# A change to a kernel

A Trainium2 kernel in raw Bass. Each change is traced through the code before it is run; then its result is given, and at the end why.

## The inputs

From the reference program:

~~~python
kernel_name = 'mk_adj_preln_d1_adj_r2_1b1718'
_drawn_inputs = setup_inputs
def setup_inputs(seed: int=0):
    np.random.seed(seed)
    _w = jnp.asarray
    def _rec_inputs():
        import jax
        import jax.numpy as jnp
        _gk = jax.random.key(seed)
        x = -0.0001538 + 1 * jax.random.normal(jax.random.fold_in(_gk, 1), (128, 128, 384), jnp.float32)
        _a = jax.random.bernoulli(jax.random.fold_in(_gk, 2), 0.125, (128, 128, 128))
        _a = jnp.logical_or(_a, jnp.swapaxes(_a, -1, -2))
        _a = jnp.logical_or(_a, jnp.eye(128, dtype=bool))
        adj = _a
        return (x, adj)
    x, adj = _rec_inputs()
    def _L0_gnn_setup():
        import jax, jax.numpy as jnp
        import numpy as np
        B, S, H = (4, 1024, 384)
        NUM_HEADS = 6
        HEAD_SIZE = H // NUM_HEADS
        NEG = -9000000000000000.0
        def _heads(x):
            b, s, _ = x.shape
            return x.reshape(b, s, NUM_HEADS, HEAD_SIZE).transpose(0, 2, 1, 3)
        key = jax.random.key(seed)
        ks = jax.random.split(key, 10)
        seq_inputs = jax.random.normal(ks[0], (B, S, H), dtype=jnp.float32)
        gm = jax.random.randint(ks[1], (B, S, S), 0, 2) > 0
        graph_mask = gm | jnp.eye(S, dtype=bool)[None]
        sc = 1.0 / np.sqrt(H)
        Wq = jax.random.normal(ks[2], (H, H), dtype=jnp.float32) * sc
        bq = jnp.zeros((H,), dtype=jnp.float32)
        Wk = jax.random.normal(ks[3], (H, H), dtype=jnp.float32) * sc
        bk = jnp.zeros((H,), dtype=jnp.float32)
        Wv = jax.random.normal(ks[4], (H, H), dtype=jnp.float32) * sc
        bv = jnp.zeros((H,), dtype=jnp.float32)
        Wf = jax.random.normal(ks[5], (H, H), dtype=jnp.float32) * sc
        bf = jnp.zeros((H,), dtype=jnp.float32)
        return {'seq_inputs': seq_inputs, 'Wq': Wq, 'bq': bq, 'Wk': Wk, 'bk': bk, 'Wv': Wv, 'bv': bv, 'Wf': Wf, 'bf': bf, 'graph_mask': graph_mask}
    _L0_gnn_all = _L0_gnn_setup()
    _L0_gnn_in = {k: v for k, v in _L0_gnn_all.items() if k in ('Wq', 'bq', 'Wk', 'bk', 'Wv', 'bv', 'Wf', 'bf')}
    del _L0_gnn_all
    return {'x': x, 'adj': adj, 'L0_gnn_Wq': _L0_gnn_in['Wq'], 'L0_gnn_bq': _L0_gnn_in['bq'], 'L0_gnn_Wk': _L0_gnn_in['Wk'], 'L0_gnn_bk': _L0_gnn_in['bk'], 'L0_gnn_Wv': _L0_gnn_in['Wv'], 'L0_gnn_bv': _L0_gnn_in['bv'], 'L0_gnn_Wf': _L0_gnn_in['Wf'], 'L0_gnn_bf': _L0_gnn_in['bf']}
def setup_inputs(seed=0):
    import zlib
    import numpy as np
    out = dict(_drawn_inputs(seed))
    spreads = {'L0_gnn_bq': (0.0, 0.8),
     'L0_gnn_bk': (0.0, 0.8),
     'L0_gnn_bv': (0.0, 0.1),
     'L0_gnn_bf': (0.0, 0.1)}
    factors = {}
    for name, (base, spread) in spreads.items():
        noise = np.random.default_rng([zlib.crc32(name.encode()), seed]).standard_normal(out[name].shape)
        drawn = base * np.exp(spread * noise) if base else spread * noise
        out[name] = jnp.asarray(drawn.astype(out[name].dtype))
    for name, factor in factors.items():
        out[name] = (out[name] * factor).astype(out[name].dtype)
    return out
~~~

## The kernel

This version passes the check below. Parts that the changes do not touch are left out, as marked.

~~~python
from contextlib import ExitStack
import concourse.bass as bass
from concourse import mybir
F32 = mybir.dt.float32
F16 = mybir.dt.float16
I32 = mybir.dt.int32
U8 = mybir.dt.uint8
ALU = mybir.AluOpType
ACT = mybir.ActivationFunctionType
AX = mybir.AxisListType
GRAPHS, NODES, FEAT = 128, 128, 384
HEADS, HEAD = 6, 64
PAIRS = HEADS // 2
KT = FEAT // 128
GROUP = 4
COLS = GROUP * NODES
DUOS = GRAPHS // 2
RING = 4
NEG = -9000000000000000.0
EPS = 1e-5
SCALE = 1.0 / HEAD ** 0.5
LOAD, STATS, NORM, TURN, AHEAD, VALUES = 7, 6, 5, 4, 2, 1
CONTEXT, LATE = 2, 3
EXPONENT = 0x7F800000
TOP = 16.0
TINY = 2.0 ** -100
FIRST, LOOP_END = 4, 56
ENDING = DUOS - 2
IN_PLACE = DUOS - RING
def graph_attention(nc, x, adj, Wq, bq, Wk, bk, Wv, bv, Wf, bf, out):
    ctx = ExitStack()
    with ctx:
        def sb(name, shape, dt=F32):
            return ctx.enter_context(nc.sbuf_tensor(name, shape, dt))
        def ps(name, shape):
            return ctx.enter_context(nc.psum_tensor(name, shape, F32))
        def sem(name):
            return ctx.enter_context(nc.semaphore(name))
# ... lines 39 to 83 left out
        parts = sb("parts", [128, 2, 2, 2, HEADS * NODES], F16)
        pt = sb("pt", [128, 2, 2, 2 * HEADS, NODES], F16)
        ct_hi = sb("ct_hi", [128, 2, 2, PAIRS, NODES], F16)
        ct_lo = sb("ct_lo", [128, 2, 2, PAIRS, NODES], F16)
        y = sb("y", [128, 2, FEAT])
        ps_s = ps("ps_s", [128, 2, 2, 512])
        ps_qk = [ps(f"ps_qk{i}", [128, COLS]) for i in range(2)]
        ps_m = ps("ps_m", [128, 2, 512])
# ... lines 92 to 128 left out
        masked = sem("masked")
# ... lines 130 to 132 left out
        probs_ready = sem("probs_ready")
        parts_hi = sem("parts_hi")
        parts_lo = sem("parts_lo")
        turned = [[sem(f"turned{b}{i}") for i in range(2)] for b in range(2)]
        ct_ps = sem("ct_ps")
        ct_hi_ready = sem("ct_hi_ready")
        ct_lo_ready = sem("ct_lo_ready")
        proj_ps = sem("proj_ps")
        xb_ready = sem("xb_ready")
        y_ready = sem("y_ready")
        stored = [sem(f"stored{i}") for i in range(2)]
        def valid(u):
            return not isinstance(u, int) or 0 <= u < DUOS
        def wait(eng, semaphore, value):
            if not isinstance(value, int) or value > 0:
                eng.wait_ge(semaphore, value)
        def slots(eng, slot, ending, weights=lambda t: None):
            for t in range(-LOAD, FIRST):
                weights(t)
                slot(t, t % RING)
            with eng.Fori(FIRST, LOOP_END - RING + 1, RING) as base:
                for i in range(RING):
                    slot(base + i, i)
            for t in range(LOOP_END, ENDING):
                slot(t, t % RING)
            ending()
        TILE = [(0, 0), (1, 0), (1, 1), (0, 1), (1, 2), (0, 2)]
# ... lines 160 to 164 left out
        def _(sp):
            def load_weight(n, w):
                sp.dma_start(w_raw[n][:, :, :], w.rearrange("(k p) n -> p k n", p=128)).then_inc(w_loaded[n], 16)
            def weights(t):
                if t == 2 - LOAD:
                    load_weight("q", Wq)
                    load_weight("k", Wk)
            def slot(t, k):
# ... lines 173 to 184 left out
                def store_first():
                    if valid(t - LATE):
                        wait(sp, y_ready, 2 * (t - LATE) + 1)
                        sp.dma_start(out_rows[:, bass.ds(2 * (t - LATE), 1), :].rearrange("n g f -> n (g f)"),
                                     y[:, 0, :]).then_inc(stored[0], 16)
# ... lines 190 to 198 left out
                def load_residual():
                    if valid(t):
                        if not static or t >= FIRST:
                            wait(sp, parts_lo, 2 * t - 1)
                        sp.dma_start(x_res[:, k, :, :], x_rows[:, bass.ds(2 * t, 2), :]).then_inc(xr_loaded[k], 16)
                def turn_first():
                    if valid(t - 1):
                        if static:
                            wait(sp, parts_lo, 2 * t - 1)
                        sp.dma_start_transpose(pt[:, (k - 1) % 2, 0, :, :], parts[:, (k - 1) % 2, 0, :, :].rearrange("p a n -> p (a n)")
                                               ).then_inc(turned[(k - 1) % 2][0], 16)
                def store_second():
                    if valid(t - LATE):
                        wait(sp, y_ready, 2 * (t - LATE) + 2)
                        sp.dma_start(out_rows[:, bass.ds(2 * (t - LATE) + 1, 1), :].rearrange("n g f -> n (g f)"),
                                     y[:, 1, :]).then_inc(stored[1], 16)
                def turn_second():
                    if valid(t - 1):
                        if static:
                            wait(sp, parts_lo, 2 * t)
                        sp.dma_start_transpose(pt[:, (k - 1) % 2, 1, :, :], parts[:, (k - 1) % 2, 1, :, :].rearrange("p a n -> p (a n)")
                                               ).then_inc(turned[(k - 1) % 2][1], 16)
                store_first()
                turn_h()
# ... lines 223 to 232 left out
                if k % 2 == 0 and valid(t + 2) and (not static or t >= -2):
                    at = 1 - k // 2
                    wait(sp, mask_ready, t)
                    sp.dma_start(adj_in[:, at, :, :], adj_rows[:, bass.ds(2 * t + GROUP, GROUP), :]
                                 ).then_inc(adj_loaded[at], 16)
            def ending():
                def load_residual(u):
                    wait(sp, y_ready, 2 * (u - RING) + 2)
                    sp.dma_start(x_res[:, u % RING, :, :], x_rows[:, 2 * u:2 * u + 2, :]).then_inc(xr_loaded[u % RING], 16)
                def turn(i, u):
                    wait(sp, parts_lo, 2 * u + 1 + i)
                    sp.dma_start_transpose(pt[:, u % 2, i, :, :], parts[:, u % 2, i, :, :].rearrange("p a n -> p (a n)")
                                           ).then_inc(turned[u % 2][i], 16)
                def store(i, u):
                    wait(sp, y_ready, 2 * u + 1 + i)
                    sp.dma_start(out_rows[:, 2 * u + i, :], x_res[:, u % RING, i, :] if u >= IN_PLACE else y[:, i, :]
                                 ).then_inc(stored[i], 16)
                load_residual(62)
                store(0, 59)
                turn(0, 61)
                store(1, 59)
                load_residual(63)
                turn(1, 61)
                turn(0, 62)
                turn(1, 62)
                store(0, 60)
# ... lines 259 to 265 left out
            for i in range(2):
                sp.wait_ge(stored[i], 16 * DUOS)
        @block.tensor
        def _(pe):
            mm = nc.tensor.matmul
            def split_product(psum, parts_a, parts_b, inc):
                todo = [(a, b, i) for i in range(KT) for a, b in ((0, 0), (0, 1), (1, 0))]
                for n, (a, b, i) in enumerate(todo):
                    last = mm(psum, parts_a[a](i), parts_b[b](i), start=n == 0, stop=n == len(todo) - 1)
                last.then_inc(*inc)
            def output_bias():
                pe.wait_ge(bv_ready, 1)
                pe.wait_ge(w_loaded["f"], 16)
                for i in range(KT):
                    last = mm(ps_s[:, 0, 0, 0:FEAT], bv_wide[:, i, :], w_raw["f"][:, i, :], start=i == 0, stop=i == KT - 1)
                last.then_inc(ob_ps, 1)
            def turn_bias():
                pe.wait_ge(b_loaded, 48)
                nc.tensor.transpose(ps_s[:, 1, 0, 0:3 * KT], bias_rows[:, :], ident[0:3 * KT, 0:3 * KT]).then_inc(bias_ps, 1)
            def turn_largest(c):
                pe.wait_ge(largest_ready, 2 * c + 1)
                nc.tensor.transpose(ps_s[0:2, c, 1, 0:128], largest[:, 2 * c:2 * c + 2], ident[:, :]).then_inc(largest_ps, 1)
            def spread_power(c):
                pe.wait_ge(diagonal_ready, c + 1)
                mm(ps_s[:, c, 1, 128:130], ones[0:2, :], diagonal[:, c, :], start=True, stop=True).then_inc(power_ps, 1)
            def weights(t):
                if t == -4:
                    turn_bias()
                    turn_largest(0)
                if t == -3:
                    spread_power(0)
            pe.wait_ge(pool_const, 6)
            def value_product(to, i, ku, inc):
                at = slice(i * NODES, (i + 1) * NODES)
                split_product(to, [lambda n: ht[:, ku // 2, ku % 2, n, at], lambda n: ht[:, ku // 2, ku % 2, KT + n, at]],
                              [lambda n: w_hi["v"][:, n, :], lambda n: w_lo["v"][:, n, :]], inc)
            def projection_product(to, i, b, inc):
                split_product(to, [lambda n: ct_hi[:, b, i, n, :], lambda n: ct_lo[:, b, i, n, :]],
                              [lambda n: w_hi["f"][:, n, :], lambda n: w_lo["f"][:, n, :]], inc)
            def score_products(i, group, cols):
                for pair in range(PAIRS):
                    for n, (a, b) in enumerate(((q_hi, k_hi), (q_hi, k_lo), (q_lo, k_hi))):
                        for odd in range(2):
                            rows = slice(odd * HEAD, (odd + 1) * HEAD)
                            last = mm(ps_s[:, i, odd, pair * NODES:(pair + 1) * NODES], a[rows, group, pair, cols],
                                      b[rows, group, pair, cols], start=n == 0, stop=n == 2)
                last.then_inc(scores_ps, 1)
            def context_products(to, i, ku):
                for pair in range(PAIRS):
                    at = slice(pair * NODES, (pair + 1) * NODES)
                    for n, (a, b) in enumerate(((v_hi, 0), (v_lo, 0), (v_hi, HEADS))):
                        for odd in range(2):
                            rows = slice(odd * HEAD, (odd + 1) * HEAD)
                            f = (2 * pair + odd) * HEAD
                            last = mm(to[rows, at], a[:, ku, i, f:f + HEAD],
                                      pt[:, ku % 2, i, b + odd * PAIRS + pair, :], start=n == 0, stop=n == 2)
                return last
            def slot(t, k):
# ... lines 324 to 365 left out
                def scores(i):
                    if not valid(t):
                        return
                    at = (k % 2) * 2 + i
                    cols = slice(at * NODES, (at + 1) * NODES)
                    wait(pe, masked, 2 * (t - 1) + 1 + i)
                    if i == 0 and k % 2 == 0:
                        wait(pe, qk_out, 3 * t + 6)
                    if static and t == 0 and i == 0:
                        wait(pe, ob_ready, 1)
                        wait(pe, unscale_ready, 3)
                    score_products(i, k // 2, cols)
                def context(i, u, ku):
                    if not valid(u):
                        return
                    wait(pe, turned[ku % 2][i], 8 * (u - ku % 2) + 16)
                    if i == 1:
                        wait(pe, v_ready, 2 * (t + VALUES) + 2)
                    else:
                        wait(pe, y_ready, 2 * (t - LATE) + 2)
                    last = context_products(ps_m[:, i, :], i, ku)
                    if i == 0:
                        last.then_inc(ct_ps, 1)
                if static and t == -1:
                    qk_tile(0)
# ... lines 391 to 409 left out
            def ending():
                def scores(i, u):
                    wait(pe, masked, 2 * (u - 1) + 1 + i)
                    if i == 0 and u == ENDING:
                        wait(pe, qk_out, 6 * DUOS // 2)
                    at = (u % 2) * 2 + i
                    score_products(i, u % RING // 2, slice(at * NODES, (at + 1) * NODES))
                def context(u):
                    for i in (1, 0):
                        wait(pe, turned[u % 2][i], 8 * (u - u % 2) + 16)
                        last = context_products(ps_qk[i] if u == 62 else ps_m[:, i, :], i, u % RING)
                        if i == 0:
                            last.then_inc(ct_ps, 1)
                scores(0, 62)
                scores(1, 62)
                wait(pe, ct_lo_ready, 60)
                projection_product(ps_m[:, 1, 0:FEAT], 0, 59 % 2, (proj_ps, 1))
                value_product(ps_m[:, 0, 0:FEAT], 0, 63 % RING, (v_ps, 1))
# ... lines 428 to 430 left out
                scores(1, 63)
                wait(pe, y_ready, 2 * 59 + 1)
                wait(pe, v_ready, 2 * 63 + 1)
                context(60)
                wait(pe, ct_lo_ready, 61)
                wait(pe, y_ready, 2 * 59 + 2)
                projection_product(ps_qk[0][:, 0:FEAT], 0, 60 % 2, (proj_ps, 1))
                wait(pe, v_ready, 2 * 63 + 2)
                projection_product(ps_qk[1][:, 0:FEAT], 1, 60 % 2, (proj_ps, 1))
                context(61)
                wait(pe, y_ready, 2 * 60 + 2)
                context(62)
                wait(pe, ct_lo_ready, 62)
                wait(pe, masked, 2 * 63 + 1)
                for i in range(2):
                    projection_product(ps_s[:, 0, i, 0:FEAT], i, 61 % 2, (proj_ps, 1))
                wait(pe, ct_lo_ready, 63)
                wait(pe, masked, 2 * 63 + 2)
                projection_product(ps_s[:, 1, 0, 0:FEAT], 0, 62 % 2, (proj_ps, 1))
                for i in range(2):
                    wait(pe, turned[1][i], 8 * 62 + 16)
                    context_products(ps_m[:, i, :], i, 63 % RING).then_inc(ct_ps, 1)
                    if i == 0:
                        projection_product(ps_s[:, 1, 1, 0:FEAT], 1, 62 % 2, (proj_ps, 1))
                for i in range(2):
                    wait(pe, ct_lo_ready, 64 + i)
                    wait(pe, y_ready, 2 * 61 + 1 + i)
                    projection_product(ps_s[:, 0, i, 0:FEAT], i, 63 % 2, (proj_ps, 1))
            slots(pe, slot, ending, weights)
        @block.scalar
        def _(act):
# ... lines 462 to 464 left out
            def upper_weight(n):
                i = "qkvf".index(n)
                act.wait_ge(scale_ready, i // 2 + 1)
                activation(w_hi[n][:, :, :], w_raw[n][:, :, :], ACT.Copy, scale=w_scale[:, i:i + 1]
                           ).then_inc(w_hi_ready, 1)
            def weights(t):
                if t == -3:
                    upper_weight("q")
                    upper_weight("k")
            def slot(t, k):
                static = isinstance(t, int)
                def qk_upper(i):
# ... lines 477 to 484 left out
                    activation((q_hi, k_hi)[which][:, 1 - k // 2, pair, :], ps_qk[(k + i) % 2][:, :], ACT.Identity,
                               bias=qk_bias[:, which, pair:pair + 1]).then_inc(qk_hi_ready, 1)
                def v_upper(i):
                    u = t + VALUES
                    if not valid(u):
                        return
                    wait(act, v_ps, 2 * u + 1 + i)
                    wait(act, ct_ps, u - RING + 1)
                    activation(v_hi[:, (k + VALUES) % RING, i, :], ps_m[:, i, 0:FEAT], ACT.Copy).then_inc(v_hi_ready, 1)
                def exponentials(i, odd, u=t - 1, b=(k - 1) % 2):
                    if not valid(u):
                        return
                    if odd == 0:
                        wait(act, max_ready, 2 * u + 1 + i)
                    for hd in range(odd * PAIRS, (odd + 1) * PAIRS):
                        last = activation(s[:, b, i, hd, :], s[:, b, i, hd, :], ACT.Exp,
                                          bias=neg_max[:, b, i, hd:hd + 1], accum_out=sums[:, b, i, hd:hd + 1])
                    if odd == 1:
                        last.then_inc(exp_done, 1)
                def upper_context():
                    u = t - LATE
                    if not valid(u):
                        return
                    b = (k - LATE) % 2
                    wait(act, ct_ps, u + 1)
                    wait(act, proj_ps, 2 * u - 2)
                    activation(ct_hi[:, b, :, :, :].rearrange("p g a n -> p g (a n)"), ps_m[:, :, 0:FEAT],
                               ACT.Copy).then_inc(ct_hi_ready, 1)
                def upper_probs(i):
                    u = t - 1
                    if not valid(u):
                        return
                    wait(act, probs_ready, 2 * u + 1 + i)
                    b = (k - 1) % 2
                    wait(act, turned[b][i], 8 * (u - b))
                    activation(parts[:, (k - 1) % 2, i, 0, :], s[:, (k - 1) % 2, i, :, :].rearrange("p h n -> p (h n)"),
                               ACT.Copy).then_inc(parts_hi, 1)
# ... lines 522 to 567 left out
            def ending():
                def upper_context(u):
                    wait(act, ct_ps, u + 1)
                    wait(act, proj_ps, 2 * u - 2)
                    if u == 62:
                        for i in range(2):
                            last = activation(ct_hi[:, u % 2, i, :, :].rearrange("p a n -> p (a n)"), ps_qk[i][:, 0:FEAT], ACT.Copy)
                    else:
                        last = activation(ct_hi[:, u % 2, :, :, :].rearrange("p g a n -> p g (a n)"), ps_m[:, :, 0:FEAT], ACT.Copy)
                    last.then_inc(ct_hi_ready, 1)
                def last_upper_context(i):
                    wait(act, ct_ps, 64 + i)
                    wait(act, proj_ps, 2 * 61 + 2)
                    activation(ct_hi[:, 1, i, :, :].rearrange("p a n -> p (a n)"), ps_m[:, i, 0:FEAT], ACT.Copy
                               ).then_inc(ct_hi_ready, 1)
                def exponentials(i, u):
                    wait(act, max_ready, 2 * u + 1 + i)
                    for hd in range(HEADS):
                        last = activation(s[:, u % 2, i, hd, :], s[:, u % 2, i, hd, :], ACT.Exp,
                                          bias=neg_max[:, u % 2, i, hd:hd + 1], accum_out=sums[:, u % 2, i, hd:hd + 1])
                    last.then_inc(exp_done, 1)
                def upper_probs(i, u):
                    wait(act, probs_ready, 2 * u + 1 + i)
                    wait(act, turned[u % 2][i], 8 * (u - u % 2))
                    activation(parts[:, u % 2, i, 0, :], s[:, u % 2, i, :, :].rearrange("p h n -> p (h n)"), ACT.Copy
                               ).then_inc(parts_hi, 1)
                def v_upper(i):
                    wait(act, v_ps, 2 * 63 + 1 + i)
                    wait(act, ct_ps, 60)
                    activation(v_hi[:, 63 % RING, i, :], ps_m[:, 0, 0:FEAT] if i == 0 else ps_qk[1][:, 0:FEAT], ACT.Copy
                               ).then_inc(v_hi_ready, 1)
                upper_context(59)
                exponentials(0, 61)
                exponentials(1, 61)
                upper_probs(0, 61)
                v_upper(0)
                exponentials(0, 62)
                upper_probs(1, 61)
                exponentials(1, 62)
                v_upper(1)
                upper_context(60)
                upper_probs(0, 62)
                upper_probs(1, 62)
                exponentials(0, 63)
                exponentials(1, 63)
                upper_context(61)
                upper_probs(0, 63)
                upper_probs(1, 63)
                upper_context(62)
                last_upper_context(0)
# ... lines 618 to 620 left out
        def _(dve):
            tt = nc.vector.tensor_tensor
            scalar = nc.vector.tensor_scalar
            def low_weights(names):
                for n in names:
                    i = "qkvf".index(n)
                    dve.wait_ge(w_hi_ready, i + 1)
                    nc.vector.scalar_tensor_tensor(out=w_lo[n][:, :, :], in0=w_raw[n][:, :, :],
                                                   scalar=w_scale[:, i:i + 1], in1=w_hi[n][:, :, :],
                                                   op0=ALU.mult, op1=ALU.subtract).then_inc(w_lo_ready, 1)
            def largest_of(n):
                i = "qkvf".index(n)
                dve.wait_ge(w_loaded[n], 16)
                nc.vector.tensor_reduce(largest[:, i:i + 1], w_raw[n][:, :, :], AX.XY, ALU.max,
                                        apply_absolute_value=True).then_inc(largest_ready if n in "vf" else scale_step, 1)
            def largest_of_bias():
                dve.wait_ge(bias_ps, 1)
                nc.vector.tensor_copy(bv_col[:, :], ps_s[:, 1, 0, 2 * KT:3 * KT]).then_inc(bv_turned, 1)
                nc.vector.tensor_reduce(largest_bias[:, :], ps_s[:, 1, 0, 0:2 * KT].rearrange("p (a k) -> p a k", a=2), AX.X,
                                        ALU.max, apply_absolute_value=True).then_inc(scale_step, 1)
                dve.wait_ge(scale_step, 3)
                tt(largest[:, 0:2], largest[:, 0:2], largest_bias[:, :], ALU.max).then_inc(largest_ready, 1)
            def common_power(c, steps):
                dve.wait_ge(largest_ps, c + 1)
                nc.vector.tensor_reduce(overall[:, c:c + 1], ps_s[0:2, c, 1, 0:128], AX.X, ALU.max).then_inc(scale_step, 1)
                dve.wait_ge(scale_step, steps + 1)
                scalar(bounded[:, c:c + 1], overall[:, c:c + 1], TINY, None, ALU.max).then_inc(scale_step, 1)
# ... lines 648 to 668 left out
            def scales_vf():
                scales(1, 8)
                dve.wait_ge(scale_step, 13)
                tt(unscale[:, 1:2], step_of[:, 2:3], step_of[:, 3:4], ALU.mult).then_inc(unscale_ready, 1)
            def output_bias():
                dve.wait_ge(ob_ps, 1)
                dve.wait_ge(bf_loaded, 16)
                tt(out_bias[:, :], ps_s[:, 0, 0, 0:FEAT], bf_rows[:, :], ALU.add).then_inc(ob_ready, 1)
# ... lines 677 to 689 left out
                def residual(i, u=t - LATE):
                    if not valid(u):
                        return
                    wait(dve, proj_ps, 2 * u + 1 + i)
                    if i == 0:
                        wait(dve, xb_ready, u + 1)
                    wait(dve, stored[i], 16 * u)
                    ku = u % RING if static else (k - LATE) % RING
                    nc.vector.scalar_tensor_tensor(out=y[:, i, :], in0=ps_m[:, 1 - i, 0:FEAT], scalar=unscale[:, 1:2],
                                                   in1=x_res[:, ku, i, :], op0=ALU.mult, op1=ALU.add
                                                   ).then_inc(y_ready, 1)
# ... lines 701 to 710 left out
                def reciprocals(i, u=t - 1, b=(k - 1) % 2):
                    if not valid(u):
                        return
                    wait(dve, exp_done, 2 * u + 1 + i)
                    nc.vector.reciprocal(inv_sums[:, b, i, :], sums[:, b, i, :]).then_inc(inv_ready, 1)
                def masked_scores(i, u, b):
                    if not valid(u):
                        return
                    wait(dve, scores_ps, 2 * u + 1 + i)
                    wait(dve, mask_ready, u + 1)
                    wait(dve, parts_lo, 2 * u - 3 + i)
                    nc.vector.scalar_tensor_tensor(
                        out=s[:, b, i, :, :], in0=ps_s[:, i, :, 0:PAIRS * NODES], scalar=unscale[:, 0:1],
                        in1=mask[:, i:i + 1, :].to_broadcast([128, HEADS, NODES]),
                        op0=ALU.mult, op1=ALU.add).then_inc(masked, 1)
                def maxima(i, u, b):
                    if not valid(u):
                        return
                    wait(dve, masked, 2 * u + 1 + i)
                    nc.vector.tensor_reduce(neg_max[:, b, i, :], s[:, b, i, :, :], AX.X, ALU.max,
                                            negate=True).then_inc(max_ready, 1)
# ... lines 732 to 740 left out
                def spread_done():
                    if valid(t + STATS):
                        wait(dve, bn_done, 2 * (t + STATS) + 2)
                def mean_and_variance():
                    if not valid(t + STATS):
                        return
                    b = (k + STATS) % 2
                    for i in range(2):
                        nc.vector.bn_aggr(moments[:, b, i, :], stats[:, b, i, :]).then_inc(moments_ready, 1)
                def lower_context():
                    u = t - LATE
                    if not valid(u):
                        return
                    b = (k - LATE) % 2
                    wait(dve, ct_hi_ready, u + 1)
                    tt(ct_lo[:, b, :, :, :].rearrange("p g a n -> p g (a n)"), ps_m[:, :, 0:FEAT],
                       ct_hi[:, b, :, :, :].rearrange("p g a n -> p g (a n)"), ALU.subtract).then_inc(ct_lo_ready, 1)
                def lower_probs(i):
                    u = t - 1
                    if not valid(u):
                        return
                    wait(dve, parts_hi, 2 * u + 1 + i)
                    tt(parts[:, (k - 1) % 2, i, 1, :], s[:, (k - 1) % 2, i, :, :].rearrange("p h n -> p (h n)"),
                       parts[:, (k - 1) % 2, i, 0, :],
                       ALU.subtract).then_inc(parts_lo, 1)
                def lower_v(i):
                    u = t + VALUES
                    if not valid(u):
                        return
                    wait(dve, v_hi_ready, 2 * u + 1 + i)
                    tt(v_lo[:, (k + VALUES) % RING, i, :], ps_m[:, i, 0:FEAT], v_hi[:, (k + VALUES) % RING, i, :],
                       ALU.subtract).then_inc(v_ready, 1)
# ... lines 773 to 816 left out
            def ending():
                def masked_scores(i, u):
                    wait(dve, scores_ps, 2 * u + 1 + i)
                    wait(dve, mask_ready, u + 1)
                    wait(dve, parts_lo, 2 * u - 3 + i)
                    nc.vector.scalar_tensor_tensor(
                        out=s[:, u % 2, i, :, :], in0=ps_s[:, i, :, 0:PAIRS * NODES], scalar=unscale[:, 0:1],
                        in1=mask[:, i:i + 1, :].to_broadcast([128, HEADS, NODES]),
                        op0=ALU.mult, op1=ALU.add).then_inc(masked, 1)
                def maxima(i, u):
                    wait(dve, masked, 2 * u + 1 + i)
                    nc.vector.tensor_reduce(neg_max[:, u % 2, i, :], s[:, u % 2, i, :, :], AX.X, ALU.max,
                                            negate=True).then_inc(max_ready, 1)
                def reciprocals(i, u):
                    wait(dve, exp_done, 2 * u + 1 + i)
                    nc.vector.reciprocal(inv_sums[:, u % 2, i, :], sums[:, u % 2, i, :]).then_inc(inv_ready, 1)
                def lower_context(u):
                    wait(dve, ct_hi_ready, u + 1)
                    if u == 62:
                        for i in range(2):
                            last = tt(ct_lo[:, u % 2, i, :, :].rearrange("p a n -> p (a n)"), ps_qk[i][:, 0:FEAT],
                                      ct_hi[:, u % 2, i, :, :].rearrange("p a n -> p (a n)"), ALU.subtract)
                    else:
                        last = tt(ct_lo[:, u % 2, :, :, :].rearrange("p g a n -> p g (a n)"), ps_m[:, :, 0:FEAT],
                                  ct_hi[:, u % 2, :, :, :].rearrange("p g a n -> p g (a n)"), ALU.subtract)
                    last.then_inc(ct_lo_ready, 1)
                def last_lower_context(i):
                    wait(dve, ct_hi_ready, 64 + i)
                    tt(ct_lo[:, 1, i, :, :].rearrange("p a n -> p (a n)"), ps_m[:, i, 0:FEAT],
                       ct_hi[:, 1, i, :, :].rearrange("p a n -> p (a n)"), ALU.subtract).then_inc(ct_lo_ready, 1)
                def lower_v(i):
                    wait(dve, v_hi_ready, 2 * 63 + 1 + i)
                    tt(v_lo[:, 63 % RING, i, :], ps_m[:, 0, 0:FEAT] if i == 0 else ps_qk[1][:, 0:FEAT],
                       v_hi[:, 63 % RING, i, :], ALU.subtract).then_inc(v_ready, 1)
                def lower_probs(i, u):
                    wait(dve, parts_hi, 2 * u + 1 + i)
                    tt(parts[:, u % 2, i, 1, :], s[:, u % 2, i, :, :].rearrange("p h n -> p (h n)"), parts[:, u % 2, i, 0, :],
                       ALU.subtract).then_inc(parts_lo, 1)
                def residual(i, u, product):
                    wait(dve, proj_ps, 2 * u + 1 + i)
                    wait(dve, xb_ready, u + 1)
                    if u < IN_PLACE:
                        wait(dve, stored[i], 16 * u)
                    nc.vector.scalar_tensor_tensor(out=x_res[:, u % RING, i, :] if u >= IN_PLACE else y[:, i, :],
                                                   in0=product[:, 0:FEAT], scalar=unscale[:, 1:2],
                                                   in1=x_res[:, u % RING, i, :], op0=ALU.mult, op1=ALU.add
                                                   ).then_inc(y_ready, 1)
                masked_scores(1, 61)
                maxima(1, 61)
                lower_context(59)
                reciprocals(0, 61)
                masked_scores(0, 62)
                maxima(0, 62)
                reciprocals(1, 61)
                masked_scores(1, 62)
                maxima(1, 62)
                residual(0, 59, ps_m[:, 1, :])
                lower_v(0)
                reciprocals(0, 62)
                masked_scores(0, 63)
                maxima(0, 63)
                residual(1, 59, ps_qk[0])
                reciprocals(1, 62)
                masked_scores(1, 63)
                maxima(1, 63)
                lower_v(1)
                lower_context(60)
                residual(0, 60, ps_qk[0])
                reciprocals(0, 63)
                residual(1, 60, ps_qk[1])
                reciprocals(1, 63)
                lower_context(61)
                lower_probs(0, 63)
                lower_probs(1, 63)
                lower_context(62)
                residual(0, 61, ps_s[:, 0, 0, :])
                residual(1, 61, ps_s[:, 0, 1, :])
                last_lower_context(0)
                residual(0, 62, ps_s[:, 1, 0, :])
                last_lower_context(1)
                residual(1, 62, ps_s[:, 1, 1, :])
                residual(0, 63, ps_s[:, 0, 0, :])
                residual(1, 63, ps_s[:, 0, 1, :])
            slots(dve, slot, ending, weights)
        @block.gpsimd
        def _(pool):
# ... lines 903 to 906 left out
            nc.gpsimd.memset(eps[:, :], EPS).then_inc(pool_const, 1)
            pool.wait_ge(pool_const, 5)
            nc.gpsimd.affine_select(out=ident[:, :], in_=ident[:, :], compare_op=ALU.not_equal, fill=1.0, base=0,
                                    pattern=[[-1, 128]], channel_multiplier=1).then_inc(pool_const, 1)
            pool.wait_ge(pool_const, 6)
            def weights(t):
                if t == -2:
                    pool.wait_ge(bv_turned, 1)
                    nc.gpsimd.tensor_copy(bv_wide[:, :, :], bv_col[:, :].unsqueeze(2).to_broadcast([128, KT, 128])
                                          ).then_inc(bv_ready, 1)
            def slot(t, k):
                static = isinstance(t, int)
                def factors():
                    u, b = t + STATS, (k + STATS) % 2
                    if not valid(u):
                        return
                    wait(pool, h_ready, u - 1)
                    wait(pool, moments_ready, 2 * u + 2)
                    nc.gpsimd.tensor_tensor(rstd[:, b, :, 0:1], moments[:, b, :, 1:2],
                                            eps[:, :].unsqueeze(1).to_broadcast([128, 2, 1]), ALU.add
# ... lines 927 to 937 left out
                def wait_for_mask():
                    if valid(t):
                        if k % 2 == 0:
                            wait(pool, adj_loaded[k // 2], 4 * (t - k) + 16)
                        wait(pool, masked, 2 * t)
                def mask_of():
                    if not valid(t):
                        return
                    nc.gpsimd.tensor_scalar(mask[:, :, :], adj_in[:, k // 2, 2 * (k % 2):2 * (k % 2) + 2, :], -NEG, NEG,
                                            ALU.mult, ALU.add).then_inc(mask_ready, 1)
                def lower_h(u, b):
                    if not valid(u):
                        return
                    wait(pool, h_hi_ready, u + 1)
                    nc.gpsimd.tensor_tensor(h_parts[:, b, 1, :], h[:, b, :, :, :].rearrange("p a g n -> p (a g n)"),
                                            h_parts[:, b, 0, :], ALU.subtract).then_inc(h_lo_ready, 1)
                def biased_x():
                    u, r = t - 1, (k - 1) % RING
                    if not valid(u):
                        return
                    if static and u == 0:
                        pool.wait_ge(ob_ready, 1)
                    wait(pool, xr_loaded[r], 4 * (u - r) + 16)
                    nc.gpsimd.tensor_tensor(x_res[:, r, :, :], x_res[:, r, :, :],
                                            out_bias[:, :].unsqueeze(1).to_broadcast([128, 2, FEAT]), ALU.add
                                            ).then_inc(xb_ready, 1)
                def normalised(i):
                    u, b = t - 1, (k - 1) % 2
                    if not valid(u):
                        return
                    wait(pool, inv_ready, 2 * u + 1 + i)
                    nc.gpsimd.tensor_tensor(s[:, b, i, :, :], s[:, b, i, :, :],
                                            inv_sums[:, b, i, :].unsqueeze(2).to_broadcast([128, HEADS, NODES]),
                                            ALU.mult).then_inc(probs_ready, 1)
# ... lines 972 to 985 left out
            def ending():
                def mask_of(u):
                    if u % 2 == 0:
                        wait(pool, adj_loaded[u % RING // 2], 4 * (u - u % RING) + 16)
                    wait(pool, masked, 2 * u)
                    nc.gpsimd.tensor_scalar(mask[:, :, :], adj_in[:, u % RING // 2, 2 * (u % 2):2 * (u % 2) + 2, :], -NEG, NEG,
                                            ALU.mult, ALU.add).then_inc(mask_ready, 1)
                def normalised(i, u):
                    wait(pool, inv_ready, 2 * u + 1 + i)
                    nc.gpsimd.tensor_tensor(s[:, u % 2, i, :, :], s[:, u % 2, i, :, :],
                                            inv_sums[:, u % 2, i, :].unsqueeze(2).to_broadcast([128, HEADS, NODES]),
                                            ALU.mult).then_inc(probs_ready, 1)
                def lower_probs(i, u):
                    wait(pool, parts_hi, 2 * u + 1 + i)
                    nc.gpsimd.tensor_tensor(parts[:, u % 2, i, 1, :], s[:, u % 2, i, :, :].rearrange("p h n -> p (h n)"),
                                            parts[:, u % 2, i, 0, :], ALU.subtract).then_inc(parts_lo, 1)
                def biased_x(u):
                    wait(pool, xr_loaded[u % RING], 4 * (u - u % RING) + 16)
                    nc.gpsimd.tensor_tensor(x_res[:, u % RING, :, :], x_res[:, u % RING, :, :],
                                            out_bias[:, :].unsqueeze(1).to_broadcast([128, 2, FEAT]), ALU.add
                                            ).then_inc(xb_ready, 1)
                mask_of(62)
                normalised(0, 61)
                normalised(1, 61)
                mask_of(63)
                lower_probs(0, 61)
                normalised(0, 62)
                lower_probs(1, 61)
                normalised(1, 62)
                lower_probs(0, 62)
                lower_probs(1, 62)
                normalised(0, 63)
                normalised(1, 63)
                for u in range(61, DUOS):
                    biased_x(u)
            slots(pool, slot, ending, weights)
_INS = ["x", "adj"] + [f"L0_gnn_{n}" for n in ("Wq", "bq", "Wk", "bk", "Wv", "bv", "Wf", "bf")]
def kernel(**inputs):
    import numpy as _np
    import concourse.bacc as _bacc
    from concourse import mybir as _mybir
    from concourse.bass_utils import run_bass_kernel_spmd as _run
    nc = _bacc.Bacc("TRN2", target_bir_lowering=False, num_devices=1)
    arrays, args = {}, []
    for name in _INS:
        a = _np.ascontiguousarray(inputs[name])
        arrays[f"in_{name}"] = a
        args.append(nc.dram_tensor(f"in_{name}", a.shape, _mybir.dt.from_np(a.dtype), kind="ExternalInput").ap())
    shape = inputs["x"].shape
    args.append(nc.dram_tensor("out_0", shape, _mybir.dt.float32, kind="ExternalOutput").ap())
    graph_attention(nc, *args)
    r = _run(nc, [arrays], core_ids=[0])
    return r.results[0]["out_0"]
~~~

## The check

Each version is built for the chip and then run in the instruction-level simulator with its race detector on. The run must end, and the outputs must be finite and agree with the reference within bounds. A version can fail by a data race, a semaphore race, a deadlock, NaN or inf, wrong values, a read of memory that it has not written, or a refusal by the build. The simulator fills memory that was never written with NaN and refuses most reads of bytes that still belong to an earlier tile.

## Change 1, to the kernel above

~~~diff
--- before.py
+++ after.py
@@ -241,6 +241,7 @@
                     sp.dma_start(x_res[:, u % RING, :, :], x_rows[:, 2 * u:2 * u + 2, :]).then_inc(xr_loaded[u % RING], 16)
                 def turn(i, u):
                     wait(sp, parts_lo, 2 * u + 1 + i)
+                    wait(sp, ct_ps, u - 1)
                     sp.dma_start_transpose(pt[:, u % 2, i, :, :], parts[:, u % 2, i, :, :].rearrange("p a n -> p (a n)")
                                            ).then_inc(turned[u % 2][i], 16)
                 def store(i, u):
@@ -250,9 +251,9 @@
                 load_residual(62)
                 store(0, 59)
                 turn(0, 61)
+                turn(1, 61)
                 store(1, 59)
                 load_residual(63)
-                turn(1, 61)
                 turn(0, 62)
                 turn(1, 62)
                 store(0, 60)
@@ -414,12 +415,15 @@
                         wait(pe, qk_out, 6 * DUOS // 2)
                     at = (u % 2) * 2 + i
                     score_products(i, u % RING // 2, slice(at * NODES, (at + 1) * NODES))
-                def context(u):
-                    for i in (1, 0):
+                def context(u, banks):
+                    for i in range(2):
                         wait(pe, turned[u % 2][i], 8 * (u - u % 2) + 16)
-                        last = context_products(ps_qk[i] if u == 62 else ps_m[:, i, :], i, u % RING)
-                        if i == 0:
+                        last = context_products(banks[i], i, u % RING)
+                        if u == 63 or i == 1:
                             last.then_inc(ct_ps, 1)
+                values_banks = [ps_m[:, i, :] for i in range(2)]
+                first_banks = [ps_s[:, 0, i, :] for i in range(2)]
+                second_banks = [ps_s[:, 1, i, :] for i in range(2)]
                 scores(0, 62)
                 scores(1, 62)
                 wait(pe, ct_lo_ready, 60)
@@ -431,31 +435,27 @@
                 scores(1, 63)
                 wait(pe, y_ready, 2 * 59 + 1)
                 wait(pe, v_ready, 2 * 63 + 1)
-                context(60)
+                context(60, values_banks)
                 wait(pe, ct_lo_ready, 61)
                 wait(pe, y_ready, 2 * 59 + 2)
                 projection_product(ps_qk[0][:, 0:FEAT], 0, 60 % 2, (proj_ps, 1))
                 wait(pe, v_ready, 2 * 63 + 2)
                 projection_product(ps_qk[1][:, 0:FEAT], 1, 60 % 2, (proj_ps, 1))
-                context(61)
-                wait(pe, y_ready, 2 * 60 + 2)
-                context(62)
+                wait(pe, masked, 2 * 63 + 1)
+                context(61, first_banks)
+                wait(pe, masked, 2 * 63 + 2)
+                context(62, second_banks)
                 wait(pe, ct_lo_ready, 62)
-                wait(pe, masked, 2 * 63 + 1)
                 for i in range(2):
-                    projection_product(ps_s[:, 0, i, 0:FEAT], i, 61 % 2, (proj_ps, 1))
+                    projection_product(ps_m[:, i, 0:FEAT], i, 61 % 2, (proj_ps, 1))
+                context(63, first_banks)
                 wait(pe, ct_lo_ready, 63)
-                wait(pe, masked, 2 * 63 + 2)
-                projection_product(ps_s[:, 1, 0, 0:FEAT], 0, 62 % 2, (proj_ps, 1))
                 for i in range(2):
-                    wait(pe, turned[1][i], 8 * 62 + 16)
-                    context_products(ps_m[:, i, :], i, 63 % RING).then_inc(ct_ps, 1)
-                    if i == 0:
-                        projection_product(ps_s[:, 1, 1, 0:FEAT], 1, 62 % 2, (proj_ps, 1))
+                    wait(pe, y_ready, 2 * 60 + 1 + i)
+                    projection_product(ps_qk[i][:, 0:FEAT], i, 62 % 2, (proj_ps, 1))
                 for i in range(2):
                     wait(pe, ct_lo_ready, 64 + i)
-                    wait(pe, y_ready, 2 * 61 + 1 + i)
-                    projection_product(ps_s[:, 0, i, 0:FEAT], i, 63 % 2, (proj_ps, 1))
+                    projection_product(ps_s[:, 1, i, 0:FEAT], i, 63 % 2, (proj_ps, 1))
             slots(pe, slot, ending, weights)
         @block.scalar
         def _(act):
@@ -569,16 +569,12 @@
                 def upper_context(u):
                     wait(act, ct_ps, u + 1)
                     wait(act, proj_ps, 2 * u - 2)
-                    if u == 62:
-                        for i in range(2):
-                            last = activation(ct_hi[:, u % 2, i, :, :].rearrange("p a n -> p (a n)"), ps_qk[i][:, 0:FEAT], ACT.Copy)
-                    else:
-                        last = activation(ct_hi[:, u % 2, :, :, :].rearrange("p g a n -> p g (a n)"), ps_m[:, :, 0:FEAT], ACT.Copy)
-                    last.then_inc(ct_hi_ready, 1)
+                    activation(ct_hi[:, u % 2, :, :, :].rearrange("p g a n -> p g (a n)"),
+                               ps_m[:, :, 0:FEAT] if u < 61 else ps_s[:, u - 61, :, 0:FEAT], ACT.Copy).then_inc(ct_hi_ready, 1)
                 def last_upper_context(i):
                     wait(act, ct_ps, 64 + i)
                     wait(act, proj_ps, 2 * 61 + 2)
-                    activation(ct_hi[:, 1, i, :, :].rearrange("p a n -> p (a n)"), ps_m[:, i, 0:FEAT], ACT.Copy
+                    activation(ct_hi[:, 1, i, :, :].rearrange("p a n -> p (a n)"), ps_s[:, 0, i, 0:FEAT], ACT.Copy
                                ).then_inc(ct_hi_ready, 1)
                 def exponentials(i, u):
                     wait(act, max_ready, 2 * u + 1 + i)
@@ -600,18 +596,18 @@
                 exponentials(0, 61)
                 exponentials(1, 61)
                 upper_probs(0, 61)
-                v_upper(0)
                 exponentials(0, 62)
                 upper_probs(1, 61)
+                v_upper(0)
                 exponentials(1, 62)
                 v_upper(1)
+                upper_probs(0, 62)
                 upper_context(60)
-                upper_probs(0, 62)
+                exponentials(0, 63)
                 upper_probs(1, 62)
-                exponentials(0, 63)
                 exponentials(1, 63)
+                upper_probs(0, 63)
                 upper_context(61)
-                upper_probs(0, 63)
                 upper_probs(1, 63)
                 upper_context(62)
                 last_upper_context(0)
@@ -832,17 +828,12 @@
                     nc.vector.reciprocal(inv_sums[:, u % 2, i, :], sums[:, u % 2, i, :]).then_inc(inv_ready, 1)
                 def lower_context(u):
                     wait(dve, ct_hi_ready, u + 1)
-                    if u == 62:
-                        for i in range(2):
-                            last = tt(ct_lo[:, u % 2, i, :, :].rearrange("p a n -> p (a n)"), ps_qk[i][:, 0:FEAT],
-                                      ct_hi[:, u % 2, i, :, :].rearrange("p a n -> p (a n)"), ALU.subtract)
-                    else:
-                        last = tt(ct_lo[:, u % 2, :, :, :].rearrange("p g a n -> p g (a n)"), ps_m[:, :, 0:FEAT],
-                                  ct_hi[:, u % 2, :, :, :].rearrange("p g a n -> p g (a n)"), ALU.subtract)
-                    last.then_inc(ct_lo_ready, 1)
+                    tt(ct_lo[:, u % 2, :, :, :].rearrange("p g a n -> p g (a n)"),
+                       ps_m[:, :, 0:FEAT] if u < 61 else ps_s[:, u - 61, :, 0:FEAT],
+                       ct_hi[:, u % 2, :, :, :].rearrange("p g a n -> p g (a n)"), ALU.subtract).then_inc(ct_lo_ready, 1)
                 def last_lower_context(i):
                     wait(dve, ct_hi_ready, 64 + i)
-                    tt(ct_lo[:, 1, i, :, :].rearrange("p a n -> p (a n)"), ps_m[:, i, 0:FEAT],
+                    tt(ct_lo[:, 1, i, :, :].rearrange("p a n -> p (a n)"), ps_s[:, 0, i, 0:FEAT],
                        ct_hi[:, 1, i, :, :].rearrange("p a n -> p (a n)"), ALU.subtract).then_inc(ct_lo_ready, 1)
                 def lower_v(i):
                     wait(dve, v_hi_ready, 2 * 63 + 1 + i)
@@ -862,8 +853,8 @@
                                                    in1=x_res[:, u % RING, i, :], op0=ALU.mult, op1=ALU.add
                                                    ).then_inc(y_ready, 1)
                 masked_scores(1, 61)
+                lower_context(59)
                 maxima(1, 61)
-                lower_context(59)
                 reciprocals(0, 61)
                 masked_scores(0, 62)
                 maxima(0, 62)
@@ -871,32 +862,33 @@
                 masked_scores(1, 62)
                 maxima(1, 62)
                 residual(0, 59, ps_m[:, 1, :])
-                lower_v(0)
                 reciprocals(0, 62)
                 masked_scores(0, 63)
                 maxima(0, 63)
+                lower_v(0)
+                reciprocals(1, 62)
                 residual(1, 59, ps_qk[0])
-                reciprocals(1, 62)
                 masked_scores(1, 63)
                 maxima(1, 63)
                 lower_v(1)
                 lower_context(60)
+                reciprocals(0, 63)
+                lower_probs(1, 62)
+                reciprocals(1, 63)
                 residual(0, 60, ps_qk[0])
-                reciprocals(0, 63)
+                lower_probs(0, 63)
                 residual(1, 60, ps_qk[1])
-                reciprocals(1, 63)
                 lower_context(61)
-                lower_probs(0, 63)
                 lower_probs(1, 63)
                 lower_context(62)
-                residual(0, 61, ps_s[:, 0, 0, :])
-                residual(1, 61, ps_s[:, 0, 1, :])
+                residual(0, 61, ps_m[:, 0, :])
+                residual(1, 61, ps_m[:, 1, :])
                 last_lower_context(0)
-                residual(0, 62, ps_s[:, 1, 0, :])
                 last_lower_context(1)
-                residual(1, 62, ps_s[:, 1, 1, :])
-                residual(0, 63, ps_s[:, 0, 0, :])
-                residual(1, 63, ps_s[:, 0, 1, :])
+                residual(0, 62, ps_qk[0])
+                residual(1, 62, ps_qk[1])
+                residual(0, 63, ps_s[:, 1, 0, :])
+                residual(1, 63, ps_s[:, 1, 1, :])
             slots(dve, slot, ending, weights)
         @block.gpsimd
         def _(pool):
@@ -1005,6 +997,7 @@
                                             out_bias[:, :].unsqueeze(1).to_broadcast([128, 2, FEAT]), ALU.add
                                             ).then_inc(xb_ready, 1)
                 mask_of(62)
+                biased_x(61)
                 normalised(0, 61)
                 normalised(1, 61)
                 mask_of(63)
@@ -1013,11 +1006,11 @@
                 lower_probs(1, 61)
                 normalised(1, 62)
                 lower_probs(0, 62)
-                lower_probs(1, 62)
                 normalised(0, 63)
                 normalised(1, 63)
-                for u in range(61, DUOS):
-                    biased_x(u)
+                wait(pool, parts_lo, 2 * 63 + 2)
+                biased_x(62)
+                biased_x(63)
             slots(pool, slot, ending, weights)
 _INS = ["x", "adj"] + [f"L0_gnn_{n}" for n in ("Wq", "bq", "Wk", "bk", "Wv", "bv", "Wf", "bf")]
 def kernel(**inputs):
~~~

### Trace

1. The diff, in order.
- SP `turn`: adds `wait(sp, ct_ps, u - 1)`. `turn(1, 61)` moves ahead of `store(1, 59)` and `load_residual(63)`.
- PE `context`: takes banks, runs i=0 then 1, and increments `ct_ps` at i=1, or at both for u=63. New homes are ps_m for 60, ps_s[:,0] for 61, ps_s[:,1] for 62 and ps_s[:,0] for 63.
- PE projections: 61 goes to ps_m, 62 to ps_qk and 63 to ps_s[:,1], with new `masked`, `ct_lo_ready` and `y_ready` waits.
- ACT: `upper_context` and `last_upper_context` read the new banks. `v_upper(0)`, `upper_probs`, `upper_context(60)`, `exponentials(0, 63)` and `upper_context(61)` are reordered.
- DVE: the lower halves and residuals read the new banks. The order changes, and `lower_probs(1, 62)` is added.
- Pool: `biased_x(61)` is earlier, `lower_probs(1, 62)` is gone, and a wait for `parts_lo` 128 stands before `biased_x(62)` and `biased_x(63)`.

2. Does the extra SP wait hang? `turn(0,61)` asks `ct_ps` 60, which context 59 gives before the ending. `turn(0,62)` asks 61, from context 60. That context needs `turned` for 60 (issued in slot t=61), `y_ready` 119 and `v_ready` 127, none of which depends on turn 62. Turn 63 asks 62, from context 61, which needs turns 61 and `masked` 127. SP has issued both turns 61 earlier. The chain is acyclic.

3. Can the moved `turn(1,61)` block `store(1,59)` harmfully? It needs `parts_lo` 124: Pool `lower_probs(1,61)` after ACT `upper_probs(1,61)`. That ACT instruction needs `probs_ready` 124 and `turned[1][1]` 480, both from earlier work. The y buffer store is needed by no later DVE residual: from pair 60 on they write `x_res` in place. `load_residual(63)` needs `y_ready` 120, from `residual(1,59)`. No cycle.

4. Bank reuse, context 60. `y_ready` 119 covers the read of ps_m[1] by `residual(0,59)`; `v_ready` 127 covers the read of ps_m[0] by `lower_v(0)`. Both waits precede `context(60, values_banks)`, so swapping the i order is covered.

5. Contexts 61 and 62. `masked` 127 follows DVE's read of ps_s[:,0] for `masked_scores(0,63)`, and 128 follows the read of ps_s[:,1]. Both are on PE before the matching context. The bank shapes `ps_s[:, u - 61, :, 0:FEAT]` and ps_m agree at [128,2,384].

6. Projection 61 overwrites ps_m, last read by `lower_context(60)`. Its `ct_lo_ready` 62 comes from `lower_context(61)`, later on DVE with `ct_lo_ready` 61 already given, so context 60 has been evacuated. The same 62 covers ps_s[:,0] before context 63, since DVE reads it after ACT's `ct_hi_ready`. Projection 62 overwrites ps_qk under `y_ready` 121 and 122, after residuals (0,60) and (1,60). Projection 63 overwrites ps_s[:,1] after `ct_lo_ready` 64, beyond 63 of `lower_context(62)`.

7. ct buffers. ct_hi[:,0] for 62 asks `proj_ps` 122, so projections 60 are done. ct_hi[:,1] for 63 asks 124, so both projections 61 are done. For 61, `proj_ps` 120 covers projections 59. The lower halves follow the upper ones. Counts of `ct_ps`: 61, 62, 63, then 64 and 65, matching `64 + i`.

8. Pool's `biased_x(61)` asks `xr_loaded[1]` = 4·60+16 = 256, the 16th load of that ring place; 62 and 63 ask the same on places 2 and 3. The late two wait for `parts_lo` 128, from DVE `lower_probs(1,63)`. On DVE that stands before `residual(0,62)`, the first to need `xb_ready` 63, so DVE and Pool do not block each other.

9. Does the DVE order hang? `lower_probs(1,62)` follows `lower_context(60)` and `reciprocals(0,63)`. The latter needs `exp_done` 127, and ACT runs `exponentials(0,63)` before `upper_probs(1,62)`. `upper_context(60)` needs only `ct_ps` 61 and `proj_ps` 118. `reciprocals(1,63)` needs `exponentials(1,63)`, then Pool normalises 63 and ACT writes `parts_hi` 127 before `upper_context(61)`. It closes without a hang.

10. `parts_lo` now has interleaved producers. After pair 61, both from Pool, it stands at 124. Pool issues `lower_probs(0, 62)`, waiting `parts_hi` 125. DVE issues `lower_probs(1, 62)`, waiting `parts_hi` 126. Each ends `.then_inc(parts_lo, 1)`. SP `turn(0,62)` waits `parts_lo` at 2·62+1 = 125 and reads parts[:,0,0], whose low half Pool writes. Can the DVE increment supply that 125?

11. What precedes the DVE increment: `parts_hi` 126 comes from ACT `upper_probs(1,62)`, which waits `probs_ready` 126 and `turned[0][1]` 496. `probs_ready` 126 is Pool's `normalised(1,62)`, and Pool's order is `normalised(1, 62)`, then `lower_probs(0, 62)`. So it shows only that the instruction before the subtraction finished. `turned[0][1]` 496 is turn 60. ACT's `exponentials(0,63)` rests on `max_ready` 127, whose `masked_scores(0,63)` waits `parts_lo` 123. `ct_ps` 61 rests on context 60. DVE's `reciprocals(0,63)` rests on ACT again. None reaches completion of Pool's `lower_probs(0,62)`.

12. Does something order the SP wait instead? Before it SP has `parts_lo` 124, `y_ready` 120 and then `ct_ps` 61; none depends on `lower_probs(0,62)`, and the DVE instruction does not wait for the turn. Thus 124+1 may come from either engine. The Trainium skill (Architecture, the big picture) says engines have separate instruction streams and synchronise only through semaphores. With DVE first, the transpose would read a low half still being written.

13. Did the old code have this at its handover? There Pool made both increments for 62, and DVE's first was (0,63), waiting `parts_hi` 127. That follows `probs_ready` 127 from `normalised(0,63)`, queued on Pool after both subtractions. The handover was behind Pool's work. In the new version (0,63) is still behind Pool's (0,62), but (1,62) is not.

14. Hidden parts of SP's ending hold turns 63 and later stores; they stand after `turn(0, 62)` and cannot order it. Banks, counts and progress close. The fault left is the wait for 125 that either of two unordered increments can meet. Timing probably puts Pool first, since ACT has two more instructions before `upper_probs(1,62)`, so values may be right in the run. The forecast is a semaphore race on `parts_lo`, ahead of the data race on `parts` that follows from it.

Verdict before the run: it fails with a semaphore race (chance of passing: 8 in 100).

### Result

The version failed with a semaphore race.

~~~text
SemaphoreRace: DVE (I-4659) increments semaphore 154:parts_lo from 125 to 126 and is not ordered after SP (I-415)'s wait for it >= 125, which can be met by Pool (I-5104) (incremented it to 125) and also by this update: on hardware the wait may pass after either.
~~~

## Trying a fix

Steps 10 to 12 found it: on `parts_lo`, SP's wait for 125 can be met by Pool's `lower_probs(0, 62)` or DVE's `lower_probs(1, 62)`. The repair must order DVE's increment after Pool's; a DVE wait for 125 at that call keeps the new work split.

~~~diff
--- before.py
+++ after.py
@@ -874,4 +874,5 @@
                 lower_context(60)
                 reciprocals(0, 63)
+                wait(dve, parts_lo, 2 * 62 + 1)
                 lower_probs(1, 62)
                 reciprocals(1, 63)
~~~

DVE cannot increment before its own wait, so only Pool can bring 125, and 126 to 128 then follow on DVE in order. The new risk is a deadlock: Pool's subtraction needs `parts_hi` 125 and `normalised(1, 62)`, whose `reciprocals(1, 62)` stands earlier on DVE, and ACT's `upper_probs(0, 62)` needs nothing after the wait. That closes. A second race hidden behind the first, perhaps in left-out lines, remains possible but unlikely. Chance of passing: 88 in 100.

The patched version passed the check.

The run confirms that the two increments are now ordered and that the ending still closes; the patched version was not run on a chip. The patch cures the fault: DVE cannot add to `parts_lo` until Pool's count is there. It gives up the overlap of DVE's `lower_probs(1, 62)` with Pool's `lower_probs(0, 62)`. The same wait on ACT before `upper_probs(1, 62)` would also order them, holding ACT instead (not run). The fix's "must order DVE's increment after Pool's" is too strict: a semaphore of its own for Pool's subtractions in the ending, with the waits' counts split to match, would also cure it.

## Why change 1 failed

The rule comes from the message and the way a wait for at least a count works: where every increment adds 1, as on `parts_lo`, an increment that the wait did not count must be ordered after that wait, or after the increments that it did count. Before the change Pool's own queue order protected these lines.

A chip could be harmed (not run): engines are ordered only by semaphores, as the Trainium skill's architecture page states. The transpose could therefore read a low half that Pool is still writing.

The trace in hindsight. The forecast was right, and steps 10 to 12 decided it. Step 14 is false in "ACT has two more instructions before `upper_probs(1,62)`": between the two upper halves stand one for `upper_context(60)` and six for `exponentials(0,63)`, seven in all. Step 12 also lists `ct_ps` 61 before SP's wait for 125, but in `turn` the `ct_ps` wait comes after the `parts_lo` wait, so at that point SP has only `ct_ps` 60; the conclusion is unaffected. Step 1 wrongly calls PE's `masked` and `ct_lo_ready` waits new: the diff only moves the `masked` waits for 127 and 128, and it leaves the `ct_lo_ready` waits as they were. Step 2's claim that context 59 comes before the ending rested on a left-out `slot` body. The result confirms the simulated order, Pool first. The follow-on data race on `parts` in step 14 is closed in the patched version too, because a count of 125 now shows that Pool's subtraction is done.

To carry over. When one of several instructions incrementing a shared semaphore moves to another engine, list the producers count by count. For each wait, check that the other engine's next increment is ordered after the wait itself, or depends on completion of the one meant, not merely of the instruction before it.
